# A change to a kernel

A Trainium2 kernel in Tile. Each change is traced through the code before it is run; then its result is given, and at the end why.

## The inputs

The reference program's inputs, by name, type and shape:

~~~text
L0_attn_X: float32 [4, 512, 512]
L0_attn_ln_w: float32 [512]
L0_attn_ln_b: float32 [512]
L0_attn_W_in: float32 [512, 1536]
L0_attn_W_out: float32 [512, 512]
L0_ffn_gate_w: float32 [512, 64]
L0_ffn_bias: float32 [64]
L0_ffn_w_gate: float32 [64, 512, 192]
L0_ffn_w_up: float32 [64, 512, 192]
L0_ffn_w_down: float32 [64, 192, 512]
L0_ffn_ws_gate: float32 [512, 192]
L0_ffn_ws_up: float32 [512, 192]
L0_ffn_ws_down: float32 [192, 512]
~~~

## The kernel

This version passes the check below. Parts that the changes do not touch are left out, as marked.

~~~python
import math
from contextlib import ExitStack
import concourse.bass as bass
import concourse.tile as tile
from concourse import mybir
from concourse.masks import make_identity
from concourse._compat import with_exitstack
F32 = mybir.dt.float32
BF = mybir.dt.bfloat16
U32 = mybir.dt.uint32
AF = mybir.ActivationFunctionType
ALU = mybir.AluOpType
AX = mybir.AxisListType
P = 128
B, S, D = 4, 512, 512
T = B * S
NT = T // P
TPB = S // P
DC = D // P
H, DH = 16, 32
HG = P // DH
NC = H // HG
ROT = DH // 2
E, K, F = 64, 6, 192
G, KG = 8, 4
EG = E // G
FH = F // 2
CAP = 96
NEG = -3.0e38
# ... lines 30 to 53 stand in the diff
    nc = tc.nc
    X = X.flatten_outer_dims()
    out = out.flatten_outer_dims()
    const = ctx.enter_context(tc.tile_pool(name="const", bufs=1))
    small = ctx.enter_context(tc.tile_pool(name="small", bufs=4))
    xp = ctx.enter_context(tc.tile_pool(name="xp", bufs=3))
    wp = ctx.enter_context(tc.tile_pool(name="wp", bufs=WS))
    dram = ctx.enter_context(tc.tile_pool(name="dram", bufs=1, space=bass.MemoryType.DRAM))
    gw = const.tile([P, DC, E], F32, name="gw")
    nc.scalar.dma_start(gw, gate_w.rearrange("(p c) e -> p c e", c=DC))
    bias_b = const.tile([P, E], F32, name="bias_b")
    nc.scalar.dma_start(bias_b, bias.partition_broadcast(P))
# ... lines 66 to 70 left out
    lnw_b = const.tile([P, D], F32, name="lnw_b")
    lnb_b = const.tile([P, D], F32, name="lnb_b")
# ... lines 73 to 77 left out
    before = const.tile([P, P], BF, name="before")
    nc.gpsimd.affine_select(out=before, in_=ones, compare_op=ALU.is_gt, fill=0.0, base=0,
                            pattern=[[1, P]], channel_multiplier=-1)
    ones8 = const.tile([P, G, G], F32, name="ones8")
    nc.gpsimd.memset(ones8, 1.0)
    lower = const.tile([P, G, G], F32, name="lower")
    nc.gpsimd.affine_select(out=lower, in_=ones8, compare_op=ALU.is_gt, fill=0.0, base=0,
                            pattern=[[1, G], [-1, G]], channel_multiplier=0)
    iota_e = const.tile([P, E], F32, name="iota_e")
    nc.gpsimd.iota(iota_e, pattern=[[1, E]], base=0, channel_multiplier=0,
                   allow_small_or_imprecise_dtypes=True)
    iota_1 = const.tile([P, E], F32, name="iota_1")
    nc.gpsimd.iota(iota_1, pattern=[[1, E]], base=1, channel_multiplier=0,
                   allow_small_or_imprecise_dtypes=True)
# ... lines 92 to 97 stand in the diff
        n = len(rows)
        st = small.tile([P, n, 6], F32, tag="st", name="st")
        mv = small.tile([P, n, 2], F32, tag="mv", name="mv")
        for i, r in enumerate(rows):
            nc.vector.bn_stats(st[:, i, :], r)
            nc.vector.bn_aggr(mv[:, i, :], st[:, i, :])
        v = small.tile([P, n], F32, tag="v", name="v")
        nc.vector.tensor_scalar(v, mv[:, :, 1], EPS, None, ALU.add)
        sd = small.tile([P, n], F32, tag="sd", name="sd")
        nc.scalar.activation(sd, v, AF.Sqrt)
        r0 = small.tile([P, n], F32, tag="r0", name="r0")
        nc.vector.reciprocal(r0, sd)
        c = small.tile([P, n], F32, tag="c", name="c")
        nc.vector.tensor_mul(c, v, r0)
        nc.vector.tensor_mul(c, c, r0)
        nc.vector.tensor_scalar(c, c, -0.5, 1.5, ALU.mult, ALU.add)
        rs = small.tile([P, n], F32, tag="rs", name="rs")
        nc.vector.tensor_mul(rs, r0, c)
        return mv, rs
    def normalize(dst, src, mv, rs, i):
        nc.vector.tensor_scalar(dst, src, mv[:, i, 0:1], rs[:, i:i + 1], ALU.subtract, ALU.mult)
    def transposed(dst, src, n, w, rows, pool, copy):
        ps = pool.tile([P, 512], F32, tag="ps", name="ps_t")
        view = ps[:w, :n * rows].rearrange("p (c r) -> p c r", c=n)
        for c in range(n):
            nc.tensor.transpose(view[:, c, :], src[:, c * w:(c + 1) * w], ident[:rows, :rows])
        copy(dst, view)
    BY_SIGMOID, BY_TANH = ("sigmoid", 0.5), ("tanh", 0.25)
    def gate_up(bT, weights, rows, psum, pool, silu=BY_SIGMOID):
        gu = psum.tile([P, 512], F32, tag="ps", name="gu")
        for c in range(DC):
            nc.tensor.matmul(gu[:rows, :2 * F].rearrange("p (w f) -> p w f", w=2),
                             lhsT=bT[:, c, :], rhs=weights[:, :, c, :], start=c == 0, stop=c == DC - 1)
        sg = pool.tile([P, F], F32, tag="sg", name="sg")
        h = pool.tile([P, F], F32, tag="h", name="h")
        if silu is BY_SIGMOID:
            nc.scalar.activation(sg[:rows], gu[:rows, 0:F], AF.Sigmoid)
            nc.vector.tensor_mul(sg[:rows], sg[:rows], gu[:rows, 0:F])
        else:
            nc.scalar.activation(sg[:rows], gu[:rows, 0:F], AF.Tanh, scale=0.5)
# ... lines 138 to 158 stand in the diff
    def load_expert(layer, e, extra):
        slot = (extra if e % (WS + WX) >= WS else wp).tile([P, 2560], F32, tag="w", name="w")
        wgu = slot[:, 0:2 * DC * F].rearrange("p (w c f) -> p w c f", w=2, c=DC)
        wd = slot[:FH, 2 * DC * F:].rearrange("p (c d) -> p c d", c=2)
        nc.sync.dma_start(wgu[:, 0], w_gate[e].rearrange("(p c) f -> p c f", c=DC))
        nc.sync.dma_start(wgu[:, 1], w_up[e].rearrange("(p c) f -> p c f", c=DC))
        nc.sync.dma_start(wd, w_down[e].rearrange("(c p) d -> p c d", p=FH))
        loaded[layer, e] = (wgu, wd)
    class Route:
        def __init__(self, layer, rp, psT, psM, xt_bufs, silu):
            self.layer, self.rp, self.psT, self.psM, self.xt_bufs, self.silu = layer, rp, psT, psM, xt_bufs, silu
            self.before_g = rp.tile([P, E], BF, name="before_g", bufs=1)
            nc.vector.memset(self.before_g, 0.0)
# ... lines 172 to 184 stand in the diff
            self.xT[g, i] = xT
        def score(self, g, i):
            lg = self.psM.tile([P, 512], F32, tag="ps", name="lg")
            for c in range(DC):
                nc.tensor.matmul(lg[:, :E], lhsT=self.xT[g, i][:, c, :], rhs=gw[:, c, :],
                                 start=c == 0, stop=c == DC - 1)
            nc.scalar.copy(self.lgs[g][:, i, :], lg[:, :E])
            if i == TPB - 1:
                scores = self.rp.tile([P, TPB, E], F32, tag="scores", name="scores")
                nc.scalar.activation(scores, self.lgs[g], AF.Sigmoid)
# ... lines 195 to 206 stand in the diff
                nc.vector.tensor_tensor(mt[:, :, 0:w], m1[:, :, 0:w], m1[:, :, w:2 * w], ALU.min)
                nc.vector.tensor_tensor(m1[:, :, 0:w], m1[:, :, 0:w], m1[:, :, w:2 * w], ALU.max)
                nc.vector.tensor_tensor(m2[:, :, 0:w], m2[:, :, 0:w], m2[:, :, w:2 * w], ALU.max)
                nc.vector.tensor_tensor(m2[:, :, 0:w], m2[:, :, 0:w], mt[:, :, 0:w], ALU.max)
            grp = rp.tile([P, TPB, G], F32, tag="grp", name="grp")
# ... lines 212 to 219 stand in the diff
            nc.vector.tensor_tensor(
                eqv, eqv, lower.rearrange("p g j -> p (g j)").unsqueeze(1).to_broadcast([P, TPB, G * G]),
                ALU.mult)
            nc.vector.tensor_add(gt, gt, eq)
            rank = rp.tile([P, TPB, G], F32, tag="rank", name="rank")
            nc.vector.tensor_reduce(rank, gt, AX.X, ALU.add)
            inn = rp.tile([P, TPB * G], F32, tag="inn", name="inn")
            off = rp.tile([P, TPB * G], F32, tag="off", name="off")
            rankf = rank.rearrange("p t g -> p (t g)")
            nc.vector.tensor_scalar(inn, rankf, float(KG), None, ALU.is_lt)
            nc.vector.tensor_scalar(off, rankf, float(KG), NEG, ALU.is_ge, ALU.mult)
            nc.vector.tensor_tensor(gs, gs, inn.unsqueeze(2).to_broadcast([P, TPB * G, EG]), ALU.mult)
            nc.vector.tensor_tensor(gs, gs, off.unsqueeze(2).to_broadcast([P, TPB * G, EG]), ALU.add)
            top = rp.tile([P, TPB, 8], F32, tag="top", name="top")
            topi = rp.tile([P, TPB, 8], U32, tag="topi", name="topi")
            for i in range(TPB):
                nc.vector.max(top[:, i, :], sb[:, i, :])
# ... lines 237 to 243 stand in the diff
            ohk = oh.rearrange("p (k t) e -> p k (t e)", k=K)
            half = K // 2
            nc.vector.tensor_add(ohk[:, 0:half], ohk[:, 0:half], ohk[:, half:K])
            M = rp.tile([P, TPB, E], BF, tag="M", name="M", bufs=2)
            Mf = M.rearrange("p t e -> p (t e)")
            nc.vector.tensor_add(Mf, ohk[:, 0], ohk[:, 1])
            nc.vector.tensor_add(Mf, Mf, ohk[:, 2])
            Ms = rp.tile([P, TPB, E], BF, tag="Ms", name="Ms", bufs=2)
            nc.vector.tensor_copy(Ms[:, 0, :], self.before_g)
            for i in range(1, TPB):
                nc.vector.tensor_add(Ms[:, i, :], Ms[:, i - 1, :], M[:, i - 1, :])
# ... lines 255 to 261 stand in the diff
            nc.vector.reciprocal(den, den)
            nc.vector.tensor_scalar(den, den, W_SCALE, None, ALU.mult)
            nc.vector.tensor_tensor(wt, wt, den.unsqueeze(2).to_broadcast([P, TPB, E]), ALU.mult)
            nc.sync.dma_start(xn_d[self.layer][g * S:(g + 1) * S, D:XW].rearrange("(t p) e -> p t e", p=P), wt)
        def send(self, g):
            rp, M, Ms = self.rp, self.M.pop(g), self.Ms.pop(g)
            pp = self.psM.tile([P, 512], F32, tag="ps", name="pp")
            n = TPB * E
# ... lines 270 to 278 stand in the diff
            ts = rp.tile([P, TPB, 8], F32, tag="top", name="ts")
# ... lines 280 to 294 stand in the diff
                    sent[self.layer].append(ins)
        def gate(self, g, i):
            self.h[g, i] = gate_up(self.xT.pop((g, i)), wsgu, P, self.psM, self.rp, self.silu)
        def turn_h(self, g, i):
            hT = self.rp.tile([FH, 2, P], F32, tag="hT", name="hT")
            transposed(hT, self.h.pop((g, i)), 2, FH, P, self.psT, nc.scalar.copy)
            self.hT[g, i] = hT
        def down(self, g, xs, i):
            t = g * TPB + i
            so = self.psM.tile([P, 512], F32, tag="ps", name="so")
            hT = self.hT.pop((g, i))
            for c in range(2):
                nc.tensor.matmul(so, lhsT=hT[:, c, :], rhs=wsd[:, c, :], start=c == 0, stop=c == 1)
            nc.vector.scalar_tensor_tensor(xs[i], so, self.silu[1], xs[i], ALU.mult, ALU.add)
            nc.sync.dma_start(total[self.layer][0][t * P:(t + 1) * P, :], xs[i])
    def experts(layer, extra, psA, psB, psD):
# ... lines 311 to 317 stand in the diff
            def load_rows(e):
                xr = ep.tile([CAP, XW], F32, tag="xr", name="xr", bufs=GA + 3)
                nc.gpsimd.indirect_dma_start(
                    out=xr, out_offset=None, in_=xn_d[layer],
                    in_offset=bass.IndirectOffsetOnAxis(ap=en[:, e, 0:1].bitcast(U32), axis=0))
                rows[e] = xr
            bTs, hs = {}, {}
            def turn(e):
                bTs[e] = ep.tile([P, DC, CAP], F32, tag="bT", name="bT")
                transposed(bTs[e], rows[e], DC, P, CAP, psA, nc.vector.tensor_copy)
            def turn_h(e):
                hT = ep.tile([FH, 2, CAP], F32, tag="hT", name="hT")
                transposed(hT, hs.pop(e)[:CAP], 2, FH, CAP, psB, nc.scalar.copy)
                return hT
            def down(e, hT):
                wd = loaded.pop((layer, e))[1]
                eo = psD.tile([P, 512], F32, tag="ps", name="eo")
                for c in range(2):
                    nc.tensor.matmul(eo[:CAP], lhsT=hT[:, c, :], rhs=wd[:, c, :],
                                     start=c == 0, stop=c == 1)
                ob = ep.tile([CAP, D], F32, tag="ob", name="ob", bufs=4)
                nc.scalar.activation(ob, eo[:CAP], AF.Copy, scale=rows.pop(e)[:, D + e:D + e + 1])
                nc.gpsimd.indirect_dma_start(
                    out=total[layer][e % 2], in_=ob, in_offset=None,
                    out_offset=bass.IndirectOffsetOnAxis(ap=en[:, e, 0:1].bitcast(U32), axis=0),
                    compute_op=ALU.add)
# ... lines 344 to 346 left out
            for e in range(E + 1):
# ... lines 348 to 351 left out
                if e > 0:
                    hT = turn_h(e - 1)
                if e < E:
                    hs[e] = gate_up(bTs.pop(e), loaded[layer, e][0], CAP, psD, ep)
                if e > 0:
                    down(e - 1, hT)
                    if e + WS + WX - 1 < E:
                        load_expert(layer, e + WS + WX - 1, extra)
    ctx.enter_context(tc.manual_schedule(engines={mybir.EngineType.PE}))
    with ExitStack() as s:
        extra = s.enter_context(tc.tile_pool(name="wx0", bufs=WX))
        psA = s.enter_context(tc.tile_pool(name="psA", bufs=2, space=bass.MemoryType.PSUM))
        psB = s.enter_context(tc.tile_pool(name="psB", bufs=2, space=bass.MemoryType.PSUM))
# ... lines 365 to 371 stand in the diff
                x = (rp if g == B - 1 else xp).tile([P, D], F32, tag=f"x{i}", name=f"x{i}", bufs=1 if g == B - 1 else 3)
                nc.sync.dma_start(x, X[t * P:(t + 1) * P, :])
# ... lines 374 to 407 stand in the diff
        slot = wp.tile([P, 2560], F32, tag="w", name="w")
        win.append(slot[:, 0:DC * D].rearrange("p (c f) -> p c f", c=DC))
        src = W_out if n == 3 else W_in[:, n * D:(n + 1) * D]
        nc.sync.dma_start(win[n], src.rearrange("(c p) f -> p c f", p=P))
    nc.scalar.dma_start(rope_sb, rope.rearrange("(i p) c -> p i c", p=P))
    nc.scalar.dma_start(lnw_b, ln_w.partition_broadcast(P))
    nc.scalar.dma_start(lnb_b, ln_b.partition_broadcast(P))
    with ExitStack() as s:
        qp = s.enter_context(tc.tile_pool(name="qp", bufs=2))
        ap = s.enter_context(tc.tile_pool(name="ap", bufs=2))
# ... lines 418 to 426 stand in the diff
        nc.gpsimd.memset(pick, 0.0)
        for j in range(HG):
            nc.gpsimd.affine_select(out=pick[j * DH:j * DH + DH], in_=pick1[j * DH:j * DH + DH],
                                    compare_op=ALU.is_equal, fill=0.0, base=0,
                                    pattern=[[-1, NC], [0, P]], channel_multiplier=1)
# ... lines 432 to 442 stand in the diff
                odd = ap.tile([P, D], F32, tag="qk", name="odd")
# ... lines 444 to 470 stand in the diff
                                     start=c == 0, stop=c == DC - 1)
                if n == 2:
                    nc.scalar.copy(v[b][:, i, :], pq)
# ... lines 474 to 481 stand in the diff
                    nc.vector.tensor_tensor(
                        rt[:, :, o:ROT:2], qk[:, :, 1 - o:ROT:2],
# ... lines 484 to 514 stand in the diff
                    scs = [psS.tile([P, 2, S], F32, tag="sc", name="sc") for _ in range(2)]
                    for j in range(HG):
                        rows = slice(j * DH, (j + 1) * DH)
                        nc.tensor.matmul(scs[j // 2][:, j % 2, :], lhsT=qT[b][rows, c, q * P:(q + 1) * P],
                                         rhs=kT[b][rows, c, :], start=True, stop=True)
# ... lines 520 to 542 stand in the diff
                    nc.tensor.matmul(scs[j // 2][:, j % 2, :], lhsT=kT[b][rows, c, kt * P:(kt + 1) * P],
                                     rhs=qT[b][rows, c, :], start=True, stop=False)
                for j in range(HG):
# ... lines 546 to 558 stand in the diff
                                     rhs=pTs[j // 2][:, j % 2, :], start=kt == 0, stop=kt == TPB - 1)
                if kt == TPB - 1:
                    nc.vector.tensor_copy(qT[b][:, c, :], cx.pop(c))
# ... lines 562 to 619 stand in the diff
            load_expert(1, e, extra)
        psA = s.enter_context(tc.tile_pool(name="psA1", bufs=2, space=bass.MemoryType.PSUM))
        psB = s.enter_context(tc.tile_pool(name="psB1", bufs=2, space=bass.MemoryType.PSUM))
        psD = s.enter_context(tc.tile_pool(name="psD1", bufs=4, space=bass.MemoryType.PSUM))
        experts(1, extra, psA, psB, psD)
        fin = s.enter_context(tc.tile_pool(name="fin", bufs=4))
        for t in range(NT):
            a = fin.tile([P, D], F32, tag="a", name="a")
            odd = fin.tile([P, D], F32, tag="odd", name="odd")
            nc.sync.dma_start(a, total[1][0][t * P:(t + 1) * P, :])
            nc.scalar.dma_start(odd, total[1][1][t * P:(t + 1) * P, :])
# ... lines 631 to 643 left out
def kernel(**inputs):
# ... lines 645 to 653 left out
    for name, a in given.items():
        arrays[f"in_{name}_dram"] = a
        args.append(nc.dram_tensor(f"in_{name}_dram", a.shape, _mybir.dt.from_np(a.dtype), kind="ExternalInput").ap())
    args.append(nc.dram_tensor("out_0_dram", (B, S, D), _mybir.dt.float32, kind="ExternalOutput").ap())
# ... lines 658 to 661 left out
~~~

## The check

Each version is built for the chip and then run in the instruction-level simulator with its race detector on. The run must end, and the outputs must be finite and agree with the reference within bounds. A version can fail by a data race, a semaphore race, a deadlock, NaN or inf, wrong values, a read of memory that it has not written, or a refusal by the build. The simulator fills memory that was never written with NaN and refuses most reads of bytes that still belong to an earlier tile. Tile gives a tile its slot at its first write; tiles of one tag take their slots in the order in which the code first writes them, while other ready work may be reordered; a deadlock over slots is found when the kernel is built.

## Change 1, to the kernel above

~~~diff
--- before.py
+++ after.py
@@ -30,24 +30,27 @@
 EPS = 1e-5
 ENT = 16
 XW = D + E
-NOSLOT = 1.0e6
 WS, WX = 5, 5
 GA = 5
 W_SCALE = 0.5 * 2.5
-def weave(*parts):
-    live = [[gen, total, 0.0] for gen, total in parts]
-    while live:
-        part = min(live, key=lambda l: l[2] / l[1])
-        try:
-            part[2] += next(part[0])
-        except StopIteration:
-            live.remove(part)
-def chain(*gens):
-    for g in gens:
-        yield from g
-def drain(gen):
-    for _ in gen:
-        pass
+class Pieces:
+    def __init__(self):
+        self.left = []
+    def add(self, pieces):
+        self.left.extend(pieces)
+    def take(self):
+        if self.left:
+            self.left.pop(0)[1]()
+    def short(self):
+        if self.left and self.left[0][0] < 1.0:
+            self.take()
+    def long(self, keep=0):
+        if sum(p[0] >= 1.0 for p in self.left) > keep:
+            self.short()
+            self.take()
+    def all(self):
+        while self.left:
+            self.take()
 @with_exitstack
 def macaron_kernel(ctx: ExitStack, tc: tile.TileContext, X, ln_w, ln_b, W_in, W_out, gate_w, bias,
                    w_gate, w_up, w_down, ws_gate, ws_up, ws_down, rope, out):
@@ -92,6 +95,9 @@
     token = const.tile([P, NT, ENT], F32, name="token")
     nc.gpsimd.memset(token, 0.0)
     nc.gpsimd.iota(token[:, :, 0].bitcast(U32), pattern=[[P, NT]], base=0, channel_multiplier=1)
+    noroom = const.tile([P, NT, 8], F32, name="noroom")
+    nc.gpsimd.iota(noroom, pattern=[[8 * P, NT], [P, 8]], base=CAP * E + 1, channel_multiplier=1,
+                   allow_small_or_imprecise_dtypes=True)
     zero = const.tile([P, XW], F32, name="zero")
     nc.gpsimd.memset(zero, 0.0)
     def norm_stats(rows):
@@ -138,21 +144,20 @@
             nc.vector.scalar_tensor_tensor(sg[:rows], sg[:rows], 1.0, gu[:rows, 0:F], ALU.add, ALU.mult)
         nc.vector.tensor_mul(h[:rows], sg[:rows], gu[:rows, F:2 * F])
         return h
-    queue = [dram.tile([CAP * E, ENT], F32, tag=f"queue{i}", name=f"queue{i}") for i in range(2)]
+    queue = [dram.tile([CAP * E + NT * 8 * P, ENT], F32, tag=f"queue{i}", name=f"queue{i}") for i in range(2)]
     xn_d = [dram.tile([T + P, XW], F32, tag=f"xn_d{i}", name=f"xn_d{i}") for i in range(2)]
     total = [[dram.tile([T + P, D], F32, tag=f"total{i}{j}", name=f"total{i}{j}") for j in range(2)]
              for i in range(2)]
     filled = []
-    def fill(layer, pool):
-        empty = pool.tile([CAP, E, ENT], F32, name="empty", bufs=1)
+    def fill(layer, pool, tag, bufs):
+        empty = pool.tile([P, E, ENT], F32, tag=tag, name="empty", bufs=bufs)
         nc.gpsimd.memset(empty, 0.0)
         nc.gpsimd.iota(empty[:, :, 0].bitcast(U32), pattern=[[0, E]], base=T, channel_multiplier=1)
-        filled.append(nc.scalar.dma_start(queue[layer].rearrange("(p e) r -> p e r", p=CAP), empty).ins)
-        nc.scalar.dma_start(xn_d[layer][T:T + P, :], zero)
-    def clear(layer):
-        nc.scalar.dma_start(total[layer][0][T:T + P, :], zero[:, :D])
-        nc.scalar.dma_start(total[layer][1].rearrange("(t p) d -> p t d", p=P),
-                            zero[:, :D].unsqueeze(1).to_broadcast([P, NT + 1, D]))
+        filled.append(nc.sync.dma_start(queue[layer][:CAP * E].rearrange("(p e) r -> p e r", p=CAP), empty[:CAP]).ins)
+        return [filled[-1], nc.sync.dma_start(xn_d[layer][T:T + P, :], zero).ins,
+                nc.sync.dma_start(total[layer][0][T:T + P, :], zero[:, :D]).ins]
+    def clear(layer, tiles):
+        return [nc.sync.dma_start(total[layer][1][t * P:(t + 1) * P, :], zero[:, :D]).ins for t in tiles]
     SENT = mybir.DependencyInfo(mybir.DependencyClass.Sync, mybir.DependencyReason.DATA)
     sent = [[], []]
     loaded = {}
@@ -172,13 +177,17 @@
             self.stats, self.xT, self.lgs, self.h, self.hT = {}, {}, {}, {}, {}
             self.M, self.Ms, self.scores = {}, {}, {}
         def begin(self, g, xs):
-            self.stats[g] = norm_stats(xs)
+            mv, rs = norm_stats(xs)
+            off = small.tile([P, TPB], F32, tag="off", name="off")
+            nc.vector.scalar_tensor_tensor(off, mv[:, :, 0], -1.0, rs, ALU.mult, ALU.mult)
+            self.stats[g] = rs, off
             self.lgs[g] = self.rp.tile([P, TPB, E], F32, tag="lgs", name="lgs")
         def turn(self, g, xs, i):
             t = g * TPB + i
             xn = self.rp.tile([P, D], F32, tag="xn", name="xn")
-            normalize(xn.rearrange("p (c q) -> p q c", c=DC),
-                      xs[i].rearrange("p (q c) -> p q c", c=DC), *self.stats[g], i)
+            rs, off = self.stats[g]
+            nc.scalar.activation(xn.rearrange("p (c q) -> p q c", c=DC), xs[i].rearrange("p (q c) -> p q c", c=DC),
+                                 AF.Identity, scale=rs[:, i:i + 1], bias=off[:, i:i + 1])
             nc.sync.dma_start(xn_d[self.layer][t * P:(t + 1) * P, 0:D], xn)
             xT = self.rp.tile([P, DC, P], F32, tag="xT", name="xT", bufs=self.xt_bufs)
             transposed(xT, xn, DC, P, P, self.psT, nc.scalar.copy)
@@ -195,12 +204,12 @@
                 self.scores[g] = scores
         def choose(self, g):
             rp, scores = self.rp, self.scores[g]
-            sb = rp.tile([P, TPB, E], F32, tag="sb", name="sb")
+            sb = rp.tile([P, TPB, E], F32, tag="sb", name="sb", bufs=1)
             nc.vector.tensor_tensor(sb, scores, bias_b.unsqueeze(1).to_broadcast([P, TPB, E]), ALU.add)
             gs = sb.rearrange("p t (g e) -> p (t g) e", g=G)
-            m1 = rp.tile([P, TPB * G, 4], F32, tag="m1", name="m1")
-            m2 = rp.tile([P, TPB * G, 4], F32, tag="m2", name="m2")
-            mt = rp.tile([P, TPB * G, 2], F32, tag="mt", name="mt")
+            m1 = rp.tile([P, TPB * G, 4], F32, tag="m1", name="m1", bufs=1)
+            m2 = rp.tile([P, TPB * G, 4], F32, tag="m2", name="m2", bufs=1)
+            mt = rp.tile([P, TPB * G, 2], F32, tag="mt", name="mt", bufs=1)
             nc.vector.tensor_tensor(m1, gs[:, :, 0:4], gs[:, :, 4:8], ALU.max)
             nc.vector.tensor_tensor(m2, gs[:, :, 0:4], gs[:, :, 4:8], ALU.min)
             for w in (2, 1):
@@ -212,8 +221,8 @@
             nc.vector.tensor_add(grp.rearrange("p t g -> p (t g)"), m1[:, :, 0], m2[:, :, 0])
             other = grp.unsqueeze(2).to_broadcast([P, TPB, G, G])
             own = grp.unsqueeze(3).to_broadcast([P, TPB, G, G])
-            gt = rp.tile([P, TPB, G, G], F32, tag="gt", name="gt")
-            eq = rp.tile([P, TPB, G, G], F32, tag="eq", name="eq")
+            gt = rp.tile([P, TPB, G, G], F32, tag="gt", name="gt", bufs=1)
+            eq = rp.tile([P, TPB, G, G], F32, tag="eq", name="eq", bufs=1)
             nc.vector.tensor_tensor(gt, other, own, ALU.is_gt)
             nc.vector.tensor_tensor(eq, other, own, ALU.is_equal)
             eqv = eq.rearrange("p t g j -> p t (g j)")
@@ -237,7 +246,7 @@
                 nc.vector.max_index(topi[:, i, :], top[:, i, :], sb[:, i, :])
             idf = rp.tile([P, K, TPB], F32, tag="idf", name="idf")
             nc.vector.tensor_copy(idf, topi[:, :, 0:K].rearrange("p t k -> p k t"))
-            oh = rp.tile([P, K * TPB, E], BF, tag="oh", name="oh")
+            oh = rp.tile([P, K * TPB, E], BF, tag="oh", name="oh", bufs=1)
             nc.vector.tensor_tensor(oh, iota_e.unsqueeze(1).to_broadcast([P, K * TPB, E]),
                                     idf.rearrange("p k t -> p (k t)").unsqueeze(2).to_broadcast([P, K * TPB, E]),
                                     ALU.is_equal)
@@ -255,7 +264,7 @@
             if g < NT // TPB - 1:
                 nc.vector.tensor_add(self.before_g, Ms[:, TPB - 1, :], M[:, TPB - 1, :])
             self.M[g], self.Ms[g] = M, Ms
-            wt = rp.tile([P, TPB, E], F32, tag="gt", name="wt")
+            wt = rp.tile([P, TPB, E], F32, tag="gt", name="wt", bufs=1)
             nc.vector.tensor_tensor(wt, scores, M, ALU.mult)
             den = rp.tile([P, TPB], F32, tag="den", name="den")
             nc.vector.tensor_reduce(den, wt, AX.X, ALU.add)
@@ -270,9 +279,9 @@
             nc.tensor.matmul(pp[:, :n], lhsT=before, rhs=M.rearrange("p t e -> p (t e)"), start=True, stop=False)
             nc.tensor.matmul(pp[:, :n], lhsT=ones, rhs=Ms.rearrange("p t e -> p (t e)"), start=False, stop=True)
             ppv = pp[:, :n].rearrange("p (t e) -> p t e", t=TPB)
-            val = rp.tile([P, TPB, E], F32, tag="eq", name="val")
+            val = rp.tile([P, TPB, E], F32, tag="eq", name="val", bufs=1)
             nc.vector.scalar_tensor_tensor(val, ppv, float(CAP), M, ALU.is_lt, ALU.mult)
-            sl = rp.tile([P, TPB, E], F32, tag="sb", name="sl")
+            sl = rp.tile([P, TPB, E], F32, tag="sb", name="sl", bufs=1)
             nc.vector.scalar_tensor_tensor(sl, ppv, float(E), iota_1.unsqueeze(1).to_broadcast([P, TPB, E]),
                                            ALU.mult, ALU.add)
             nc.vector.tensor_tensor(sl, sl, val, ALU.mult)
@@ -280,15 +289,14 @@
             for i in range(TPB):
                 nc.vector.max(ts[:, i, :], sl[:, i, :])
             none = rp.tile([P, TPB, 8], F32, tag="none", name="none")
-            nc.vector.tensor_scalar(none, ts, 0.0, NOSLOT, ALU.is_equal, ALU.mult)
+            nc.vector.scalar_tensor_tensor(none, ts, 0.0, noroom[:, g * TPB:(g + 1) * TPB, :], ALU.is_equal, ALU.mult)
             slot = rp.tile([P, TPB, 8], U32, tag="slot", name="slot", bufs=2)
             nc.vector.scalar_tensor_tensor(slot, ts, -1.0, none, ALU.add, ALU.add)
             for i in range(TPB):
                 for k in range(K):
                     ins = nc.gpsimd.indirect_dma_start(
                         out=queue[self.layer], in_=token[:, g * TPB + i, :], in_offset=None,
-                        out_offset=bass.IndirectOffsetOnAxis(ap=slot[:, i, k:k + 1], axis=0),
-                        bounds_check=E * CAP - 1, oob_is_err=False).ins
+                        out_offset=bass.IndirectOffsetOnAxis(ap=slot[:, i, k:k + 1], axis=0)).ins
                     tc.add_manual_dep(ins, filled[self.layer].name, SENT, reason="after the empty entries")
                     tc.declare_no_dep(ins, group=f"sent{self.layer}", reason="entries of their own")
                     tc.add_to_no_dep_group(f"sent{self.layer}", ins)
@@ -311,7 +319,7 @@
         with ExitStack() as s:
             ep = s.enter_context(tc.tile_pool(name=f"ep{layer}", bufs=2))
             en = ep.tile([CAP, E, ENT], F32, name="en", bufs=1)
-            ins = nc.sync.dma_start(en, queue[layer].rearrange("(p e) r -> p e r", p=CAP))
+            ins = nc.sync.dma_start(en, queue[layer][:CAP * E].rearrange("(p e) r -> p e r", p=CAP))
             for to in sent[layer]:
                 tc.add_manual_dep(ins.ins, to.name, SENT, reason="all entries are in place")
             rows = {}
@@ -365,7 +373,7 @@
         psD = s.enter_context(tc.tile_pool(name="psD", bufs=4, space=bass.MemoryType.PSUM))
         with ExitStack() as f:
             rp = f.enter_context(tc.tile_pool(name="rp0", bufs=2))
-            fill(0, rp)
+            f.enter_context(tc.manual_schedule(engines={mybir.EngineType.SP}))
             xs = []
             for t in range(NT):
                 g, i = divmod(t, TPB)
@@ -374,34 +382,42 @@
                 if i == 0:
                     xs.append([])
                 xs[g].append(x)
-            for e in range(WS + WX):
-                load_expert(0, e, extra)
-            route = Route(0, rp, psA, psD, 8, BY_SIGMOID)
+                if t == 2 * TPB - 1:
+                    fill(0, rp, "empty", 1)
+            route = Route(0, rp, psA, psD, 12, BY_SIGMOID)
             route.begin(0, xs[0])
             for i in range(TPB + 1):
                 if i < TPB:
                     route.turn(0, xs[0], i)
                 if i > 0:
                     route.score(0, i - 1)
+            rest = [lambda e=e: load_expert(0, e, extra) for e in range(WS + WX)]
+            rest += [lambda n=n: clear(0, (2 * n, 2 * n + 1)) for n in range(NT // 2)] + [lambda: clear(0, (NT,))]
+            def some(n):
+                for _ in range(min(n, len(rest))):
+                    rest.pop(0)()
+            some(2)
             for g in range(B):
                 if g + 1 < B:
                     route.begin(g + 1, xs[g + 1])
                 route.choose(g)
-                if g == 1:
-                    clear(0)
-                for i in range(TPB + 1):
-                    if g + 1 < B and i < TPB:
-                        route.turn(g + 1, xs[g + 1], i)
-                    if i > 0:
-                        route.turn_h(g, i - 1)
-                    if i < TPB:
-                        route.gate(g, i)
-                        if g + 1 < B:
-                            route.score(g + 1, i)
-                    if i == TPB:
+                parts = [(n, i) for n in ((g,) if g < 2 else (2, 3) if g == B - 1 else ()) for i in range(TPB)]
+                for j in range(max(len(parts), TPB) + 1):
+                    if g + 1 < B and j < TPB:
+                        route.turn(g + 1, xs[g + 1], j)
+                        some(2)
+                    if 0 < j <= len(parts):
+                        route.turn_h(*parts[j - 1])
+                    if j < len(parts):
+                        route.gate(*parts[j])
+                    if g + 1 < B and j < TPB:
+                        route.score(g + 1, j)
+                    if j == TPB:
                         route.send(g)
-                    if i > 0:
-                        route.down(g, xs[g], i - 1)
+                    if 0 < j <= len(parts):
+                        n, i = parts[j - 1]
+                        route.down(n, xs[n], i)
+            some(len(rest))
         experts(0, extra, psA, psB, psD)
     win = []
     for n in range(4):
@@ -418,9 +434,8 @@
         rp = s.enter_context(tc.tile_pool(name="rp1", bufs=1))
         psS = s.enter_context(tc.tile_pool(name="psS", bufs=3, space=bass.MemoryType.PSUM))
         psT = s.enter_context(tc.tile_pool(name="psT", bufs=2, space=bass.MemoryType.PSUM))
-        route = Route(1, rp, psT, psT, 4, BY_TANH)
-        fill(1, rp)
-        clear(1)
+        s.enter_context(tc.manual_schedule(engines={mybir.EngineType.Activation}))
+        route = Route(1, rp, psT, psT, 3, BY_TANH)
         pick1 = ap.tile([P, NC, P], F32, tag="qk", name="pick1")
         nc.gpsimd.memset(pick1, 1.0)
         pick = qp.tile([P, NC, P], F32, name="pick", bufs=1)
@@ -432,11 +447,8 @@
         nmq = qp.tile([P, TPB, P], F32, name="nmq", bufs=1)
         nc.gpsimd.memset(nmq, 0.0)
         nmv = nmq.rearrange("p q (j r) -> p q j r", j=HG)
-        xs, qT, kT, v, nmT = {}, {}, {}, {}, {}
-        def qkv(b):
-            qT[b] = qp.tile([P, DC, S], F32, tag="qT", name="qT")
-            kT[b] = qp.tile([P, DC, S], F32, tag="kT", name="kT")
-            v[b] = qp.tile([P, TPB, D], F32, tag="v", name="v")
+        xs, stats, qT, kT, v, nmT, hold = {}, {}, {}, {}, {}, {}, {}
+        def collect(b):
             xs[b] = []
             for i in range(TPB):
                 x = xp.tile([P, D], F32, tag=f"x{i}", name=f"x{i}")
@@ -444,27 +456,28 @@
                 rows = slice((b * TPB + i) * P, (b * TPB + i + 1) * P)
                 nc.sync.dma_start(x, total[0][0][rows, :])
                 nc.sync.dma_start(odd, total[0][1][rows, :])
-                nc.gpsimd.tensor_add(x, x, odd)
+                nc.vector.tensor_add(x, x, odd)
                 xs[b].append(x)
-            yield 0.1
-            mv, rs = norm_stats(xs[b])
-            yield 0.1
+            stats[b] = norm_stats(xs[b])
+        def prepare(b):
+            qT[b] = qp.tile([P, DC, S], F32, tag="qT", name="qT")
+            kT[b] = qp.tile([P, DC, S], F32, tag="kT", name="kT")
+            v[b] = qp.tile([P, TPB, D], F32, tag="v", name="v")
             ls = [v[b][:, i, :] for i in range(TPB)]
             for i in range(TPB):
-                normalize(ls[i], xs[b][i], mv, rs, i)
-                nc.gpsimd.tensor_add(xs[b][i], xs[b][i], ls[i])
-                yield 0.1
-            mv, rs = norm_stats(ls)
-            yield 0.1
-            lTs = {}
+                normalize(ls[i], xs[b][i], *stats[b], i)
+            stats[b] = norm_stats(ls)
+        def qkv(b):
+            ls, lTs, qks = [v[b][:, i, :] for i in range(TPB)], {}, {}
             def turn(i):
-                l = ls[i]
-                normalize(l, l, mv, rs, i)
-                nc.gpsimd.tensor_mul(l, l, lnw_b)
-                nc.gpsimd.tensor_add(l, l, lnb_b)
+                l, (mv, rs) = ls[i], stats[b]
+                nc.vector.tensor_add(xs[b][i], xs[b][i], l)
+                ln = ap.tile([P, D], F32, tag="qk", name="ln")
+                nc.vector.scalar_tensor_tensor(ln, l, mv[:, i, 0:1], lnw_b, ALU.subtract, ALU.mult)
+                nc.vector.scalar_tensor_tensor(ln, ln, rs[:, i:i + 1], lnb_b, ALU.mult, ALU.add)
                 lTs[i] = ap.tile([P, DC, P], F32, tag="lT", name="lT")
-                transposed(lTs[i], l, DC, P, P, psT, nc.scalar.copy)
-            def project(i, n):
+                transposed(lTs[i], ln, DC, P, P, psT, nc.scalar.copy)
+            def proj(i, n):
                 pq = psT.tile([P, 512], F32, tag="ps", name="pq")
                 for c in range(DC):
                     nc.tensor.matmul(pq, lhsT=lTs[i][:, c, :], rhs=win[n][:, c, :],
@@ -474,8 +487,8 @@
                     return
                 qk = ap.tile([P, H, DH], F32, tag="qk", name="qk")
                 rt = ap.tile([P, H, ROT], F32, tag="rt", name="rt")
-                qkf = qk.rearrange("p h d -> p (h d)")
-                nc.scalar.copy(qkf, pq)
+                qks[i, n] = qk.rearrange("p h d -> p (h d)")
+                nc.scalar.copy(qks[i, n], pq)
                 cosb = rope_sb[:, i, 0:ROT].unsqueeze(1).to_broadcast([P, H, ROT])
                 sinb = rope_sb[:, i, ROT:2 * ROT]
                 for o in range(2):
@@ -484,31 +497,52 @@
                         sinb[:, o:ROT:2].unsqueeze(1).to_broadcast([P, H, ROT // 2]), ALU.mult)
                 nc.vector.tensor_tensor(qk[:, :, 0:ROT], qk[:, :, 0:ROT], cosb, ALU.mult)
                 nc.vector.tensor_add(qk[:, :, 0:ROT], qk[:, :, 0:ROT], rt)
-                return qkf
-            def heads(i, n, qkf):
+            def heads(i, n):
                 to = (qT, kT)[n][b][:, :, i * P:(i + 1) * P]
                 if n == 0:
-                    transposed(to, qkf, DC, P, P, psT, lambda d, f: nc.scalar.activation(
+                    transposed(to, qks.pop((i, n)), DC, P, P, psT, lambda d, f: nc.scalar.activation(
                         d, f, AF.Copy, scale=1.0 / math.sqrt(DH)))
                 else:
-                    transposed(to, qkf, DC, P, P, psT, nc.scalar.copy)
-            turn(0)
-            yield 0.5
+                    transposed(to, qks.pop((i, n)), DC, P, P, psT, nc.scalar.copy)
+            pieces = [(0.5, lambda: turn(0))]
             for i in range(TPB):
-                q = project(i, 0)
-                yield 3.4
-                k = project(i, 1)
-                yield 3.4
-                heads(i, 0, q)
-                yield 0.5
-                project(i, 2)
-                yield 3.4
+                pieces.append((3.4, lambda i=i: proj(i, 0)))
                 if i + 1 < TPB:
-                    turn(i + 1)
-                    yield 0.5
-                heads(i, 1, k)
-                yield 0.5
-        def sums(b):
+                    pieces.append((0.5, lambda i=i: turn(i + 1)))
+                pieces.append((3.4, lambda i=i: proj(i, 1)))
+                pieces.append((0.5, lambda i=i: heads(i, 0)))
+                pieces.append((3.4, lambda i=i: proj(i, 2)))
+                pieces.append((0.5, lambda i=i: heads(i, 1)))
+            return pieces
+        def project(b):
+            def part(q):
+                po = psT.tile([P, 512], F32, tag="ps", name="po")
+                for c in range(NC):
+                    nc.tensor.matmul(po, lhsT=qT[b][:, c, q * P:(q + 1) * P], rhs=win[3][:, c, :],
+                                     start=c == 0, stop=c == NC - 1)
+                nc.vector.tensor_add(xs[b][q], xs[b][q], po)
+                if q == TPB - 1:
+                    route.begin(b, xs[b])
+            return [(3.4, lambda q=q: part(q)) for q in range(TPB)]
+        def behind(b):
+            pieces = [(0.5, lambda: route.turn(b, xs[b], 0))]
+            def scored(i):
+                route.score(b, i)
+                if i + 1 < TPB:
+                    route.turn(b, xs[b], i + 1)
+                else:
+                    route.choose(b)
+            def gated(i):
+                if i > 0:
+                    route.down(b, xs[b], i - 1)
+                route.gate(b, i)
+            for i in range(TPB):
+                pieces.append((1.4, lambda i=i: scored(i)))
+                pieces.append((4.3, lambda i=i: gated(i)))
+                pieces.append((0.3, lambda i=i: route.turn_h(b, i)))
+            pieces.append((1.7, lambda: route.down(b, xs[b], TPB - 1)))
+            return pieces
+        def sums(b, pieces, keep):
             sm = qp.tile([P, TPB, HG, NC], F32, tag="sm", name="sm")
             for c in range(NC):
                 for q in range(TPB):
@@ -520,23 +554,23 @@
                     for pair in range(2):
                         nc.vector.tensor_reduce(nmv[:, q, 2 * pair:2 * pair + 2, c], scs[pair], AX.X, ALU.max,
                                                 negate=True)
-                        for u in range(2):
-                            j = 2 * pair + u
-                            nc.scalar.activation(scs[pair][:, u, :], scs[pair][:, u, :], AF.Exp,
-                                                 bias=nmq[:, q, j * DH + c:j * DH + c + 1],
-                                                 accum_out=sm[:, q, j, c:c + 1])
-                    yield 0.9
+                    pieces.short()
+                    for j in range(HG):
+                        nc.scalar.activation(scs[j // 2][:, j % 2, :], scs[j // 2][:, j % 2, :], AF.Exp,
+                                             bias=nmq[:, q, j * DH + c:j * DH + c + 1],
+                                             accum_out=sm[:, q, j, c:c + 1])
+                    pieces.long(keep)
             nc.scalar.activation(sm, sm, AF.Ln)
             nc.vector.tensor_tensor(nmv[:, :, :, 0:NC], nmv[:, :, :, 0:NC], sm, ALU.subtract)
+        def rows_of_sums(b):
             nmT[b] = qp.tile([P, S], F32, tag="nmT", name="nmT", bufs=1)
             ps = psT.tile([P, 512], F32, tag="ps", name="ps_m")
             for q in range(TPB):
                 nc.tensor.transpose(ps[:, q * P:(q + 1) * P], nmq[:, q, :], ident)
             nc.scalar.copy(nmT[b], ps)
-            yield 0.5
-        def context(b):
+        def context(b, pieces, room):
             cx = {}
-            def exps(c, kt):
+            def scores(c, kt):
                 scs = [psS.tile([P, 2, S], F32, tag="sc", name="sct") for _ in range(2)]
                 for j in range(HG):
                     rows = slice(j * DH, (j + 1) * DH)
@@ -546,13 +580,19 @@
                     rows = slice(j * DH, j * DH + NC)
                     nc.tensor.matmul(scs[j // 2][:, j % 2, :], lhsT=pick[rows, c, :],
                                      rhs=nmT[b][rows, :], start=False, stop=True)
+                return scs
+            def exps(scs):
                 pTs = [ap.tile([P, 2, S], F32, tag="pT", name="pT", bufs=4) for _ in range(2)]
                 for pair in range(2):
                     nc.scalar.activation(pTs[pair], scs[pair], AF.Exp)
                 return pTs
             def values(c, kt, pTs):
                 if kt == 0:
-                    cx[c] = psT.tile([P, S], F32, tag="ps", name="cx")
+                    if room:
+                        cx[c] = psT.tile([P, 512], F32, tag="ps", name="cx")
+                    elif c % 2 == 0:
+                        both = psS.tile([P, 2, S], F32, tag="sc", name="cx")
+                        cx[c], cx[c + 1] = both[:, 0, :], both[:, 1, :]
                 for j in range(HG):
                     h = c * HG + j
                     nc.tensor.matmul(cx[c][j * DH:(j + 1) * DH, :], lhsT=v[b][:, kt, h * DH:(h + 1) * DH],
@@ -562,58 +602,58 @@
             held = None
             for c in range(NC):
                 for kt in range(TPB):
-                    pTs = exps(c, kt)
-                    yield 1.7
+                    scs = scores(c, kt)
+                    pieces.short()
+                    pTs = exps(scs)
                     if held is not None:
                         values(*held)
-                        yield 0.8
+                    pieces.long()
                     held = (c, kt, pTs)
             values(*held)
-            yield 0.8
-        def project(b):
-            for q in range(TPB):
-                po = psT.tile([P, 512], F32, tag="ps", name="po")
-                for c in range(NC):
-                    nc.tensor.matmul(po, lhsT=qT[b][:, c, q * P:(q + 1) * P], rhs=win[3][:, c, :],
-                                     start=c == 0, stop=c == NC - 1)
-                nc.vector.tensor_add(xs[b][q], xs[b][q], po)
-                yield 3.4
-        def behind(b):
-            route.begin(b, xs[b])
-            for i in range(TPB):
-                route.turn(b, xs[b], i)
-                yield 0.5
-                route.score(b, i)
-                yield 0.9
-            route.choose(b)
-            for i in range(TPB):
-                route.gate(b, i)
-                yield 2.6
-                route.turn_h(b, i)
-                yield 0.3
-                route.down(b, xs[b], i)
-                yield 1.7
-            route.send(b)
-            yield 0.3
+        work = Pieces()
         load_expert(1, 0, None)
-        drain(qkv(0))
+        for b in range(2):
+            collect(b)
+            prepare(b)
+        work.add(qkv(0))
+        work.all()
+        first = small.tile([P, 1], F32, tag="first", name="first")
+        started = nc.vector.tensor_copy(first, kT[0][:, DC - 1, S - 1:S]).ins
+        for ins in fill(1, ap, "pT", 4) + clear(1, range(NT + 1)):
+            tc.add_manual_dep(ins, started.name, SENT, reason="behind the loads of the sums")
         for b in range(B):
-            beside = []
             if b > 0:
-                beside.append(project(b - 1))
+                if b + 1 < B:
+                    prepare(b + 1)
+                work.add(project(b - 1))
             if b + 1 < B:
-                beside.append(qkv(b + 1))
-            weave((sums(b), 14.5), (chain(*beside), 13.8 * (b > 0) + 52.0 * (b + 1 < B)))
+                work.add(qkv(b + 1))
+            if b == B - 1:
+                work.add(behind(b - 1))
+            sums(b, work, 2 if b in (0, B - 1) else 0)
             if b + 2 == B:
+                work.all()
                 for e in range(1, 4):
                     load_expert(1, e, None)
+            elif b < B - 1:
+                work.all()
+            if 0 < b < B - 1:
+                work.add(behind(b - 1))
+            for _ in range(3 if 0 < b < B - 1 else 2):
+                work.take()
+            rows_of_sums(b)
+            context(b, work, b in (0, B - 1))
+            work.all()
             if b > 0:
-                weave((context(b), 42.0), (behind(b - 1), 27.0))
-            else:
-                drain(context(b))
-        drain(project(B - 1))
+                route.send(b - 1)
+            if b + 2 < B:
+                collect(b + 2)
+        for p in project(B - 1):
+            p[1]()
         load_expert(1, 4, None)
-        drain(behind(B - 1))
+        for p in behind(B - 1):
+            p[1]()
+        route.send(B - 1)
     with ExitStack() as s:
         extra = s.enter_context(tc.tile_pool(name="wx1", bufs=WX))
         for e in range(WS, WS + WX):
~~~

### Trace

1. Hunks in order.
- `weave` gives way to `Pieces`; `NOSLOT` goes.
- `noroom` [P,16,8] by iota; `queue` grows by 16384 rows; `fill` and `clear` move to the sync queue.
- `Route.begin`/`turn`: normalising by ScalarE `Identity` with `rs`, `off`.
- `choose`/`send`: `bufs=1` on sb, m1, m2, mt, gt, eq, oh; the scatter loses `bounds_check`.
- Layer 0 loop: manual SP order, xT bufs 12, `some`, `parts`.
- Layer 1: manual ACT order, xT bufs 3, `collect`/`prepare`/`qkv` split, `ln` in tag qk.
- `context`: `cx` from psT when `room`, otherwise from psS tag sc.
- Main loop: pieces taken inside `sums` and `context`; `fill(1)` borrows tag pT.

2. Scatter indices. `noroom[p,t,k] = 6145 + 1024t + 128k + p`. With `ts == 0` the slot is 6144 + 1024t + 128k + p, at most 6144 + 15360 + 896 + 127 = 22527, and the queue has 6144 + 16384 = 22528 rows. Each is unique and exact in fp32. A valid entry is pos·64 + e ≤ 95·64 + 63 = 6143. `en` reads `[:CAP * E]` only, which `fill` writes; the bounds hold.

3. `off`. The activation computes x·rs − mean·rs, equal to the old normalise. The tag "off" in `small` is separate from "off" in `rp`. Both pointers are fp32 SBUF [P,1] columns written in `begin`, and `project(b)` calls `route.begin` at its last part, before any piece of `behind(b)` runs.

4. Layer 0 xT slots. `turn` allocates and `gate` pops. Group 0: 4 tiles. At g=0, group 1 is turned while group 0 is gated; g=1 likewise. At g=2 `parts` is empty, so groups 2 and 3 are both live: 8 tiles, plus at most 4 draining, against 12 slots. At g=3 `parts` has 8 entries, j runs 0..8, `send(3)` comes at j=4 after `choose(3)`. M and Ms have 2 slots and `send(g)` is in the iteration of `choose(g)`. x tags: groups 0..2 in xp with 3 slots, group 3 in rp, so none of the 16 loads waits for a slot.

5. `bufs=1` reuse. `wt` takes gt's slot after `tensor_reduce(rank, gt, ...)`; `val` takes eq's after `tensor_add(gt, gt, eq)`; `sl` takes sb's after `max_index`. All are VectorE steps in code order, each new tile behind the last reader of the old one.

6. Clears. `rest` holds 10 loads, 8 pairs covering tiles 0..15, and tile 16; `some(len(rest))` empties it before `experts(0, ...)`. The 10 loads fill 5 + 5 slots, so none waits for a slot. `fill(0)` runs at t=7, before `send(0)` reads `filled[0]`.

7. PSUM total in layer 1: psS 3 × 2 banks + psT 2 × 1 = 8, unchanged.

8. Tag sc has 3 slots. Can `context` run with `room` false? That is b=1 and b=2. At (c=0,kt=0), `scores` allocates A and B; `exps` reads both; nothing is held. At (0,1), C and D are allocated and exped, then `values(0,0)` allocates `both`, which holds one slot until the copies of cx[0] and cx[1]. Two slots rotate from then on. At (0,2) the first four matmuls write E (j=0,1) and F (j=2,3): both need slots, freed by the exps of C and D, already issued. Since `exps(scs)` precedes `values(*held)`, each pair is released by ACT work earlier in code. At (2,0), `scores` takes the two rotating slots; exps; `values(1,3)` finishes cx[1] and its copy releases `both`. At (2,1) scores and exps, then `values(2,0)` takes a slot. This works if a new tile takes any free slot of the tag. Were slots strictly round-robin, the third allocation after `both` would wait for it while `values` stands later on the ordered PE queue. The given description, a slot at first write from what is free, fits the first reading.

9. Banks of `both`: halves are 512 fp32, one bank each. cx[0]'s VectorE copy reads bank 0 while PE writes bank 1 for cx[1]. Each head's `start=kt == 0` covers its own quadrant; the Trainium skill, PSUM — Partial Sum Buffer, states that groups in different quadrants of a bank are independent.

10. `room` true: `cx` holds one psT slot and pieces share the other. For b=0, qkv(1) has 24 pieces, 12 long. In `sums`, `long(2)` takes longs until 2 remain: proj(3,1) and proj(3,2). Step by step the order is ..., proj(3,0), proj(3,1), heads(3,0), proj(3,2), heads(3,1). No `work.all()`? For b=0, `b + 2 == B` is false and `elif b < B - 1` is true, so `work.all()` empties the list; `context(0)` gets no pieces. For b=3: project(2) gives 4 longs, behind(2) 9 longs; 11 are taken in 16 trips, leaving gated(3), turn_h(3), down(3). Two `take` calls run the first two; `down(3)` runs at `long()` after (0,0), before any `cx`. psT is then free for cx alone.

11. Pieces inside `context(1)`/`(2)`: behind(b−1) uses psT only, with both slots. Three takes run turn(0), scored(0), gated(0). xT with 3 slots: scored(i) turns i+1, gated(i) pops i, so 2 are live. rp1 has bufs=1: `h` is written in gate(i), read in turn_h(i) before gate(i+1); `hT` of i−1 is read by down in gated(i), before turn_h(i). `choose(b)` in scored(3) writes M, and `send(b-1)` follows `work.all()`.

12. Tag qk, 2 slots. Sequence: ln0 (freed by its transposes), qk(0,0), ln1 (freed within turn), qk(0,1), heads frees qk(0,0), heads frees qk(0,1). Never more than 2 live. lT: lT(i+1) is written while lT(i) lives, 2 slots; lT(i+2) comes after proj(i,2). `pick1` is released by the affine_selects; `odd` tiles by the add right after.

13. v aliasing. `turn(i)` reads `l = v[b][:, i, :]` and proj(i,2) overwrites that slice later. `xs += l` precedes it, and `ln` = (l − mean)·w·rs + b is the old (l − mean)·rs·w + b with the two factors swapped.

14. qp slots, 2 each. `prepare(b+1)` writes v[b+1] at the start of iteration b≥1; v[b−1] was last read in context(b−1), earlier in code. qT[b+1] is first written in heads, queued after project(b−1), the last reader of qT[b−1]. For b=0, tiles 0 and 1 take both slots.

15. x tags, 3 slots. `collect(2)` after iteration 0: groups 0,1,2 live. `collect(3)` after iteration 1: group 0 was stored by behind(0) in context(1). Stats in `small` (4 slots): `stats[b]` from collect is read by the next prepare; route's `rs` for b−1 lives through context(b), with allocations between being at most prepare, begin, collect.

16. wp slots. win0..3 plus expert 0 fill 5. At b=2, `work.all()` ends qkv(3), freeing win0..2 for experts 1..3; expert 4 follows project(3).

17. `fill(1, ap, "pT", 4)`: [P,64,16] fp32 is 4 KiB, the size of pT. Its DMAs wait on `first`, which reads the last column written by heads(3,1) of b=0; that needs only earlier loads. The slot returns after the DMA, before context(0) needs four.

18. Space: rp0 gains four xT slots (8 KiB) and loses doubled tiles of about 7 KiB; `noroom` adds 512 B; rp1 sheds `empty` and one xT. No total can be formed from the printed lines.

19. No certain fault was found. The riskiest new access is `both` holding one of three sc slots for two values of c; it is closed by `pTs = exps(scs)` standing before `values(*held)`. The residual risks are a slot deadlock under the new manual ACT and SP orders, then space. The forecast is a pass.

Verdict before the run: it passes the check (chance of passing: 62 in 100).

### Result

The version passed the check. It also gave the right result on a Trainium2 chip.

## Why change 1 passed

A near version failed with a data race:

~~~text
RaceCondition: Single-core race (core 0)
WRITE(queue0_105) without proper synchronization with prior op WRITE(queue0_105) that updates DMASW7_49 to 32, but this WRITE only waited on DMASW7_49 >= 16. Both are SDMA packets (numbered per (queue, engine) ring, over the whole run, in the order their producers registered them): prior is packet #15 on SWDGE queue 0 (qPoolDynamic) engine 9; current is packet #16 on SWDGE queue 0 (qPoolDynamic) engine 9: same ring (engine 9), but no packet from #15 up to (not including) #16 carries DMB or WB, and a bit on the later packet itself orders nothing before it. Remedy: DMB or WB on the earlier packe [cut]
[cut]
~~~

From that version to this one:

~~~diff
--- before.py
+++ after.py
@@ -96,6 +96,6 @@
     nc.gpsimd.memset(token, 0.0)
     nc.gpsimd.iota(token[:, :, 0].bitcast(U32), pattern=[[P, NT]], base=0, channel_multiplier=1)
-    noroom = const.tile([P, 1], F32, name="noroom")
-    nc.gpsimd.iota(noroom, pattern=[[0, 1]], base=CAP * E + 1, channel_multiplier=1,
+    noroom = const.tile([P, NT, 8], F32, name="noroom")
+    nc.gpsimd.iota(noroom, pattern=[[8 * P, NT], [P, 8]], base=CAP * E + 1, channel_multiplier=1,
                    allow_small_or_imprecise_dtypes=True)
     zero = const.tile([P, XW], F32, name="zero")
@@ -145,5 +145,5 @@
         nc.vector.tensor_mul(h[:rows], sg[:rows], gu[:rows, F:2 * F])
         return h
-    queue = [dram.tile([CAP * E + P, ENT], F32, tag=f"queue{i}", name=f"queue{i}") for i in range(2)]
+    queue = [dram.tile([CAP * E + NT * 8 * P, ENT], F32, tag=f"queue{i}", name=f"queue{i}") for i in range(2)]
     xn_d = [dram.tile([T + P, XW], F32, tag=f"xn_d{i}", name=f"xn_d{i}") for i in range(2)]
     total = [[dram.tile([T + P, D], F32, tag=f"total{i}{j}", name=f"total{i}{j}") for j in range(2)]
@@ -290,5 +290,5 @@
                 nc.vector.max(ts[:, i, :], sl[:, i, :])
             none = rp.tile([P, TPB, 8], F32, tag="none", name="none")
-            nc.vector.tensor_scalar(none, ts, 0.0, noroom, ALU.is_equal, ALU.mult)
+            nc.vector.scalar_tensor_tensor(none, ts, 0.0, noroom[:, g * TPB:(g + 1) * TPB, :], ALU.is_equal, ALU.mult)
             slot = rp.tile([P, TPB, 8], U32, tag="slot", name="slot", bufs=2)
             nc.vector.scalar_tensor_tensor(slot, ts, -1.0, none, ALU.add, ALU.add)
~~~

The weak place is the scatter in `send`. The change removes `bounds_check` and `NOSLOT`, which used to drop entries without room, so every entry is now written. `tc.declare_no_dep(..., reason="entries of their own")` takes from the 16 × 6 = 96 scatters of a layer the waits for each other's writes to `queue`, which is sound only if the rows of any two that nothing else orders are disjoint. Overflow is certain: 2048 × 6 = 12288 entries meet `CAP * E` = 6144 rows.

The iota `pattern=[[8 * P, NT], [P, 8]]` closes this. An entry with `ts == 0` goes to row 6144 + 1024t + 128k + p, its own per tile, k and partition, at most 22527 of 22528 rows.

The near version had `noroom` of shape `[P, 1]`, so every overflow of partition p went to row 6144 + p: at least 6144 writes onto 128 rows. The message reports two writes to `queue0_105`, packets #15 and #16 on one SWDGE ring. Both are scatters of `send`: `fill` writes `queue` from `nc.sync`, so the scatters are its only GpSimd writers, and only their overflow rows coincide.

The deciding rule is in the message and in the Trainium skill, DMA: Bandwidth & Descriptors: a shared queue and engine do not order two DMAs' writes; the ordering a kernel author has is the completion semaphore. `en` reads only `[:CAP * E]`, so those rows were likely harmless on a chip (not run).

The trace in hindsight. Step 2 decided it: the spill rows are unique and reach at most 22527 of 22528. It did not tie that uniqueness to `tc.declare_no_dep`, and step 19 ranked `both` as the riskiest access, while the near version broke at the scatter. Step 8 rested on a guess that a tile takes any free slot of its tag; the build found no deadlock, so three sc slots suffice. Step 18 formed no space total, as lines are left out. The pass settles space and the manual ACT and SP orders.

To carry over. When a bounds check is removed from indirect scatters declared independent of each other, compute the destination row of the overflow entries and confirm that it differs across every DMA of the group, not only across partitions, and that the table has grown to hold the largest row.
